# A change to a kernel

A Trainium2 kernel in raw Bass. Each change is traced through the code before it is run; then its result is given, and at the end why.

## The inputs

From the reference program:

~~~python
kernel_name = 'mk_adaln_ffn_d2_seqx_r4_2b4a86'
~~~

The reference program's inputs, by name, type and shape:

~~~text
x: float32 [2, 1024, 256]
fside_16xSxS_0: float32 [16, 1024, 1024]
cond_64: float32 [2, 64]
mask_BxS_bk0: bool [2, 1024]
L0_cond_g_in: float32 [256]
L0_cond_null_attn_bias: float32 [16]
L0_cond_Wq: float32 [256, 1024]
L0_cond_Wkv: float32 [256, 128]
L0_cond_Wo: float32 [1024, 256]
L0_cond_g_out: float32 [256]
L0_ffn_norm_weight: float32 [256]
L0_ffn_router_weight: float32 [16, 256]
L0_ffn_router_bias: float32 [16]
L0_ffn_fc1_weight: float32 [16, 1024, 256]
L0_ffn_fc1_bias: float32 [16, 1024]
L0_ffn_fc2_weight: float32 [16, 256, 1024]
L0_ffn_fc2_bias: float32 [16, 256]
L1_cond_wt: float32 [8, 256]
L1_cond_wg: float32 [8, 64]
L1_cond_w_gate: float32 [8, 256, 128]
L1_cond_w_up: float32 [8, 256, 128]
L1_cond_w_down: float32 [8, 128, 256]
L1_cond_sw_gate: float32 [256, 256]
L1_cond_sw_up: float32 [256, 256]
L1_cond_sw_down: float32 [256, 256]
L1_ffn_w_router: float32 [256, 8]
L1_ffn_w1: float32 [8, 256, 1024]
L1_ffn_b1: float32 [8, 1024]
L1_ffn_w2: float32 [8, 1024, 256]
L1_ffn_b2: float32 [8, 256]
~~~

## The kernel

This version passes the check below. Parts that the changes do not touch are left out, as marked.

~~~python
from contextlib import ExitStack
import concourse.bass as bass
from concourse import mybir
P = 128
F32 = mybir.dt.float32
I32 = mybir.dt.int32
U32 = mybir.dt.uint32
U8 = mybir.dt.uint8
F32R = mybir.dt.float32r
HIGH = -4096
ALU = mybir.AluOpType
ACT = mybir.ActivationFunctionType
# ... lines 13 to 42 left out
def done(n):
    return n + 1
def moe_kernel(nc, x, bias, cond, condT, mask, g_in, null_bias, wq, wkv, wo, g_out, norm_w, rw, rb,
               w1, b1, w2, b2, wt, wg, wgate, wup, wdown, wr, v1, c1, v2, c2, out, upto="end"):
    with ExitStack() as ctx:
# ... lines 48 to 176 left out
        def live_tiles(eng, name, on_tile, on_keys=None, after=None):
            nq, nk = eng.alloc_register(name + "_nq"), eng.alloc_register(name + "_nk")
            eng.reg_mov(nq, 0)
            eng.reg_mov(nk, 0)
            with eng.Fori(0, B) as b:
                first = eng.value_load(start[0:1, ds(b, 1)], min_val=0, max_val=QT)
                with eng.If(first < QT):
                    with eng.Fori(first, QT) as qt:
                        if on_tile:
                            on_tile(b, qt, eng.snap(nq))
                        if on_keys:
                            with eng.Fori(first, qt + 1) as kt:
                                on_keys(b, qt, kt, eng.snap(nq), eng.snap(nk))
                                eng.reg_add(nk, nk, 1)
                        if after:
                            after(b, qt, eng.snap(nq), eng.snap(nk))
                        eng.reg_add(nq, nq, 1)
            return nq
        with ExitStack() as ph:
# ... lines 196 to 205 left out
            PT = sb("PT", [P, 2, 4, P], into=ph)
# ... lines 207 to 212 left out
            st = sb("st", [P, 8, H], into=ph)
# ... lines 214 to 221 left out
            pT = ps("pT", [P, 2, 512], ph)
            pO = ps("pO", [P, 2, 512], ph)
            pt, pk, pv, pn = [pS[:, n] for n in range(4)]
            (q_proj, q_ready, null_done, q_step, bias_in, staged, comb_ready, bias_ready, s_done, sc_ready, k_step, p_ready,
             alpha_ready, t_done, pt_ready, pv_done, k_done, o_ready, ot_done, ot_ready, o_proj, q_done, f_step, f_root,
             row_turned, col_ready, lg_done, lg_row, lt_done, lt_kept, row_out, ot_high, dead_kept, dead_rows) = [sem("t_" + n) for n in (
                 "q_proj", "q_ready", "null_done", "q_step", "bias_in", "staged", "comb_ready", "bias_ready", "s_done",
                 "sc_ready", "k_step", "p_ready", "alpha_ready", "t_done", "pt_ready", "pv_done", "k_done", "o_ready",
# ... lines 230 to 232 left out
            KSTEP = 20
            NEGATED = (5, 9, 13, 16)
# ... lines 235 to 278 left out
            def keys_values_act(act):
                act.wait_ge(att_in, 16 * ATT_LOADS)
                act.activation(nv2[:], repeat(nv[:], 2), ACT.Copy).then_inc(nv2_ready, 1)
                act.wait_ge(nv2_turned, 1)
                act.activation(nv2T[:], pn[:, 0:P], ACT.Copy).then_inc(nv2_kept, 1)
                act.wait_ge(moments, 8)
                act.activation(mom[:, TMQ], mom[:, TMP], ACT.Sqrt).then_inc(rooted, 1)
                for half in range(2):
                    rows = slice(half * DH, (half + 1) * DH)
                    act.activation(nk2[rows, half:half + 1], nkT[rows, 0:1], ACT.Copy).then_inc(nk2_done, 1)
                def tile(b, qt, n):
                    act.wait_ge(xn_t, done(n + 1))
                    act.wait_ge(xn_kept, done(n))
                    for k in range(KD):
                        act.activation(xcol[:, k], pt[:, k * P:(k + 1) * P], ACT.Copy, scale=gcol[:, k:k + 1]).then_inc(xn_col, 1)
                    act.wait_ge(kv_done, n + 1)
                    act.activation(kT[:, ds(b * N + qt * P, P)], pk[:, 0:P], ACT.Copy).then_inc(kv_kept, 1)
                    act.activation(v_sb[:, ds(b * QT + qt, 1)].rearrange("p a d -> p (a d)"), pv[:, 0:DH],
                                   ACT.Copy).then_inc(kv_kept, 1)
# ... lines 298 to 322 left out
            with nc.Block() as block:
                @block.sync
                def _(sp):
                    for s in (bias_in, pv_done, bias_ready, row_out, k_step, k_done, q_done):
# ... lines 327 to 332 left out
                    def keys(b, qt, kt, nq, nk):
                        sp.wait_ge(bias_in, done(nk * 16))
                        sp.wait_ge(sc_ready, done(nk * 4))
                        sp.dma_start(bias_sb[:, ds(nk % 2, 1)].rearrange("p a h k -> p (a h) k"),
# ... lines 337 to 342 left out
                def _(pool):
# ... lines 344 to 346 left out
                    def keys(b, qt, kt, nq, nk):
                        pool.wait_ge(pv_done, done(nk * 4))
                        pool.wait_ge(bias_ready, done(nk * 4))
# ... lines 350 to 353 left out
                        pool.wait_ge(comb_ready, nk + 1)
                        pool.wait_ge(bias_in, done(nk * 16 + 16))
                        for g in range(4):
                            part = by_bank(bias_sb[:, ds(nk % 2, 1)].rearrange("p a h k -> p (a h) k"), g)
# ... lines 358 to 360 left out
                def _(pe):
# ... lines 362 to 374 left out
                    def turn_heads(n):
                        pe.wait_ge(o_ready, n + 1)
                        for c in range(FC):
                            ins = pe.transpose(pT[:, c // 4, (c % 4) * P:(c % 4 + 1) * P],
# ... lines 379 to 390 left out
                    def queries(b, qt, nq):
                        pe.wait_ge(xn_kept, done(projected))
                        for c in range(FC):
                            for k in range(KD):
                                ins = pe.matmul(pT[:, c // 4, (c % 4) * P:(c % 4 + 1) * P], wq_sb[:, k, c * P:(c + 1) * P],
                                                xnT[:, k, ds(b * N + qt * P, P)], start=(k == 0), stop=(k == KD - 1))
                        ins.then_inc(q_proj, 1)
                        pe.wait_ge(q_ready, nq * 2 + 2)
                        pe.wait_ge(f_step, nq * FSTEP + 1)
                        for c in range(FC):
                            ins = pe.matmul(pO[:, 0, 2 * c:2 * c + 2], qT[:, c], nk2[:], start=True, stop=True)
                        ins.then_inc(null_done, 1)
                    def keys(b, qt, kt, nq, nk):
                        pe.wait_ge(q_done, done(nq))
                        pe.wait_ge(staged, nk * 2 + 2)
                        for h in range(H):
                            at = (h % 2) * DH
                            ins = pe.matmul(pS[:, 2 * (h // 8) + h % 2, (h % 8 // 2) * P:(h % 8 // 2 + 1) * P],
                                            qT[at:at + DH, h // 2], kblk[at:at + DH, :], start=True, stop=True)
                            if h % 8 >= 6:
                                ins.then_inc(s_done, 1)
                        def turn(g):
                            pe.wait_ge(p_ready, nk * 16 + 4 * g + 4)
                            if g >= 2:
                                pe.wait_ge(pt_ready, nk * 4 + g - 1)
                            for i, h in enumerate(heads(g)):
                                ins = pe.transpose(pT[:, g % 2, i * P:(i + 1) * P], sc[:, h], ident[:])
                            ins.then_inc(t_done, 1)
                        def weigh(g):
                            pe.wait_ge(pt_ready, nk * 4 + g + 1)
                            for i, h in enumerate(heads(g)):
                                ins = pe.matmul(pO[:, h // 8, (h % 8) * DH:(h % 8 + 1) * DH], PT[:, g % 2, i], vblk[:],
                                                start=True, stop=True)
                            ins.then_inc(pv_done, 1)
                        turn(0)
                        for g in range(1, 4):
                            turn(g)
                            weigh(g - 1)
                        weigh(3)
                    def after(b, qt, nq, nk):
                        pe.wait_ge(sc_ready, done(nk * 4 + 4))
                        turn_row(nq)
                        turn_heads(nq + 1)
                        route(nq)
                        project(nq + 1)
                        turn_logits(nq)
                    tiles = pe.snap(live_tiles(pe, "pe_att", queries, keys, after))
                    turn_row(tiles)
                    route(tiles)
                    turn_logits(tiles)
                @block.scalar
                def _(act):
                    keys_values_act(act)
                    last = act.alloc_register("act_last")
                    act.reg_mov(last, T)
                    def root(n, at):
                        act.wait_ge(f_step, n * FSTEP + at)
                        act.activation(mv[:, 6:7], mv[:, 5:6], ACT.Sqrt).then_inc(f_root, 1)
                    def columns(n):
                        act.wait_ge(row_turned, n + 1)
                        act.activation(col[:].rearrange("p k t -> p (k t)"), pS[:, 0, 0:D], ACT.Copy).then_inc(col_ready, 1)
                    def rows_out(n, to, rows):
                        act.wait_ge(f_step, n * FSTEP + FSTEP)
                        act.dma_start(to, rows).then_inc(row_out, 16)
                    def dead_rows_out(n):
                        with act.If(n < 1):
                            act.wait_ge(f_step, FSTEP)
                            act.dma_start(table[0:B * N, 0:D].rearrange("(t p) d -> p t d", p=P),
                                          repeat(row[:], T)).then_inc(dead_rows, 16)
                    def dead_logits(n):
                        with act.If(n < 1):
                            act.wait_ge(lt_kept, 1)
                            act.activation(lg[:], repeat(lg_all[:, T], T), ACT.Copy).then_inc(dead_kept, 1)
                            act.wait_ge(q_done, done(1))
                            act.activation(LT[:].rearrange("e (t p) -> e t p", p=P), repeat(LT_all[:, B * N:], T),
                                           ACT.Copy).then_inc(dead_kept, 1)
                    def queries(b, qt, nq):
                        root(nq, 9)
                        act.wait_ge(q_proj, nq + 1)
                        for g in range(2):
                            act.activation(qT[:, 4 * g:4 * g + 4].rearrange("p c q -> p (c q)"), pT[:, g], ACT.Copy,
                                           scale=DH ** -0.5).then_inc(q_ready, 1)
                        root(nq, 22)
                        dead_rows_out(nq)
                    def keys(b, qt, kt, nq, nk):
                        def exps(g):
                            act.wait_ge(k_step, done(nk * KSTEP + NEGATED[g]))
# ... lines 478 to 494 stand in the diff
                        act.activation(OT[:, FC // 2:FC].rearrange("p c q -> p (c q)"), pT[:, 1], ACT.Copy).then_inc(ot_high, 1)
                        dead_logits(nq)
                        rows_out(nq, table[ds(act.snap(last) * P, P), 0:D], row[:])
                        act.reg_mov(last, b * QT + qt)
                    tiles = act.snap(live_tiles(act, "act_att", queries, keys, after))
                    root(tiles, 9)
                    root(tiles, 22)
                    columns(tiles)
                    dead_rows_out(tiles)
                    dead_logits(tiles)
                    rows_out(tiles, table[ds(act.snap(last) * P, P), 0:D], row[:])
                    act.wait_ge(dead_rows, 16)
                    act.wait_ge(row_out, done(16 * (tiles + 1)))
                    act.activation(held[:, 0:1], ones[:, 0:1], ACT.Copy)
                @block.vector
                def _(dve):
                    keys_values_dve(dve)
                    def moments_of(at, rows):
                        dve.bn_stats(st6[:], rows).then_inc(f_step, 1)
                        dve.wait_ge(f_step, at + 1)
                        dve.tensor_tensor(mv[:, 1:2], st6[:, 1:2], st6[:, 4:5], ALU.add).then_inc(f_step, 1)
                        dve.tensor_tensor(mv[:, 2:3], st6[:, 1:2], st6[:, 4:5], ALU.subtract).then_inc(f_step, 1)
                        dve.tensor_tensor(mv[:, 4:5], st6[:, 2:3], st6[:, 5:6], ALU.add).then_inc(f_step, 1)
                        dve.wait_ge(f_step, at + 4)
                        dve.tensor_scalar(mv[:, 0:1], mv[:, 1:2], 0.5, None, ALU.mult).then_inc(f_step, 1)
                        dve.tensor_tensor(mv[:, 3:4], mv[:, 2:3], mv[:, 2:3], ALU.mult).then_inc(f_step, 1)
                        dve.tensor_scalar(mv[:, 5:6], mv[:, 4:5], 1.0 / D, EPS, ALU.mult, ALU.add).then_inc(f_step, 1)
                        dve.wait_ge(f_step, at + 7)
                    last = dve.alloc_register("dve_last")
                    dve.reg_mov(last, T)
                    def turned(n):
                        dve.wait_ge(ot_done, 2 * n + 1)
                        dve.tensor_copy(OT[:, 0:FC // 2].rearrange("p c q -> p (c q)"), pT[:, 0]).then_inc(ot_ready, 1)
                    def norms(n, heads_done):
                        at = n * FSTEP
                        dve.wait_ge(o_proj, heads_done)
                        dve.tensor_copy(yr[:], pO[:, 0, 0:D]).then_inc(f_step, 1)
                        dve.wait_ge(f_step, at + 1)
                        moments_of(at + 1, yr[:])
                        dve.scalar_tensor_tensor(mv[:, 5:6], mv[:, 3:4], 0.25, mv[:, 5:6], ALU.mult, ALU.add).then_inc(f_step, 1)
                        dve.wait_ge(f_root, n * 2 + 1)
                        dve.reciprocal(mv[:, 7:8], mv[:, 6:7]).then_inc(f_step, 1)
                        dve.wait_ge(f_step, at + 10)
                        dve.tensor_scalar(yr[:], yr[:], mv[:, 0:1], mv[:, 7:8], ALU.subtract, ALU.mult).then_inc(f_step, 1)
                        dve.wait_ge(f_step, at + 11)
                        dve.tensor_tensor(yr[:], yr[:], go_b[:], ALU.mult).then_inc(f_step, 1)
                        dve.wait_ge(f_step, at + 12)
                        moments_of(at + 12, yr[:])
                        dve.tensor_tensor(mv[:, 4:5], mv[:, 0:1], mv[:, 0:1], ALU.mult).then_inc(f_step, 1)
                        dve.scalar_tensor_tensor(mv[:, 5:6], mv[:, 3:4], 0.25, mv[:, 5:6], ALU.mult, ALU.add).then_inc(f_step, 1)
                        dve.wait_ge(f_step, at + 21)
                        dve.tensor_tensor(mv[:, 5:6], mv[:, 5:6], mv[:, 4:5], ALU.add).then_inc(f_step, 1)
                        dve.wait_ge(f_root, n * 2 + 2)
                        dve.reciprocal(mv[:, 7:8], mv[:, 6:7]).then_inc(f_step, 1)
                        dve.wait_ge(f_step, at + 23)
                        dve.wait_ge(row_out, done(n * 16))
                        dve.scalar_tensor_tensor(row[:], yr[:], mv[:, 7:8], nw_b[:], ALU.mult, ALU.mult).then_inc(f_step, 1)
                    def router(n):
                        dve.wait_ge(lg_done, n + 1)
                        dve.tensor_tensor(lgr[:], pS[:, 1, 0:E0], rb_b[:], ALU.add).then_inc(lg_row, 1)
                    def keep(n):
                        tile = dve.snap(last)
                        dve.wait_ge(lg_row, n + 1)
                        dve.tensor_scalar(lg_all[:, ds(tile, 1)].rearrange("p a e -> p (a e)"), lgr[:], 1.0, None,
                                          ALU.mult).then_inc(lt_kept, 1)
                        dve.wait_ge(lt_done, n + 1)
                        dve.tensor_scalar(LT_all[:, ds(tile * P, P)], pS[0:E0, 2, 0:P], 1.0, None,
                                          ALU.mult).then_inc(q_done, 1)
                    dve.tensor_copy(pO[:, 0, 0:D], unseen[:]).then_inc(o_proj, 1)
                    def queries(b, qt, nq):
                        dve.wait_ge(ot_done, nq * 2 + 2)
                        dve.memset(st[:, LEN], 1.0).then_inc(q_step, 1)
                        dve.tensor_copy(O[:], repeat(nv[:], H)).then_inc(q_step, 1)
                        norms(nq, nq + 1)
                        dve.wait_ge(null_done, nq + 1)
                        dve.tensor_tensor(st[:, MAX], pO[:, 0, 0:H], nullb[:], ALU.add).then_inc(q_step, 1)
                    def keys(b, qt, kt, nq, nk):
                        at = nk * KSTEP
                        dve.wait_ge(q_step, nq * QSTEP + 3)
                        dve.wait_ge(k_done, done(nk * 2))
                        dve.wait_ge(k_step, done(at))
                        mine = [[by_bank(st[:, n], g) for n in range(8)] for g in range(4)]
                        def put(step, ins):
                            ins.then_inc(k_step, 1)
                        def add(g):
                            dve.wait_ge(bias_ready, done(nk * 4 + g + 1))
                            dve.wait_ge(s_done, nk * 4 + g + 1)
                            dve.tensor_tensor(by_bank(sc[:], g), pS[:, g].rearrange("p (i k) -> p i k", k=P),
                                              by_bank(bias_sb[:, ds(nk % 2, 1)].rearrange("p a h k -> p (a h) k"), g),
                                              ALU.add).then_inc(sc_ready, 1)
                        def largest(g, step):
                            dve.wait_ge(sc_ready, done(nk * 4 + g + 5))
                            put(step, dve.tensor_reduce(mine[g][TMAX], by_bank(sc[:], g), AX, ALU.max))
                        def joined(g, step, wait):
                            dve.wait_ge(k_step, done(at + wait))
                            put(step, dve.tensor_tensor(mine[g][TMAX], mine[g][TMAX], mine[g][MAX], ALU.max))
                        def shifts(g, step, wait):
                            dve.wait_ge(k_step, done(at + wait))
                            put(step, dve.tensor_tensor(mine[g][DIF], mine[g][MAX], mine[g][TMAX], ALU.subtract))
                            put(step + 1, dve.tensor_scalar(mine[g][NEG], mine[g][TMAX], -1.0, None, ALU.mult))
                        add(0)
                        largest(0, 1)
                        add(1)
                        joined(0, 2, 1)
                        largest(1, 3)
                        shifts(0, 4, 2)
                        add(2)
                        joined(1, 6, 3)
                        largest(2, 7)
                        shifts(1, 8, 6)
                        add(3)
                        joined(2, 10, 7)
                        largest(3, 11)
                        shifts(2, 12, 10)
                        joined(3, 14, 11)
# ... lines 610 to 618 stand in the diff
                            dve.wait_ge(pv_done, done(nk * 4 + 2 * half + 2))
                            mine = O[:, 8 * half:8 * half + 8].rearrange("p h d -> p (h d)")
                            dve.tensor_tensor(mine, mine, pO[:, half], ALU.add).then_inc(k_done, 1)
                    def after(b, qt, nq, nk):
                        dve.wait_ge(k_done, done(nk * 2))
                        dve.wait_ge(k_step, done(nk * KSTEP))
                        dve.reciprocal(st[:, RL], st[:, LEN]).then_inc(q_step, 1)
                        dve.wait_ge(q_step, nq * QSTEP + 4)
                        dve.tensor_tensor(O[:], O[:], bcast(st[:, RL], DH), ALU.mult).then_inc(o_ready, 1)
                        turned(nq + 1)
                        router(nq)
                        keep(nq)
                        dve.wait_ge(dead_kept, 2)
                        dve.wait_ge(dead_rows, 16)
                        dve.reg_mov(last, b * QT + qt)
                    tiles = dve.snap(live_tiles(dve, "dve_att", queries, keys, after))
                    norms(tiles, tiles + 1)
                    router(tiles)
                    keep(tiles)
                    dve.wait_ge(dead_kept, 2)
        if upto == "att":
            return
        att.close()
        with ExitStack() as picked:
            b1_sb = sb("b1_sb", [P, E0, FC], into=picked)
            b2_sb = sb("b2_sb", [P, E0, D], into=picked)
            with ExitStack() as ph:
                top = sb("top", [P, 2, T], into=ph)
                chunk = sb("chunk", [P, CAP // 8, CW], into=ph)
                best = sb("best", [P, CAP], into=ph)
                pick = sb("pick", [P, CAP], U32, into=ph)
                pickf = sb("pickf", [P, CAP], into=ph)
                lists = sb("lists", [E0, CPE, CAP], into=ph)
                merge = sb("merge", [E0, 2, CPE // 2, CAP], into=ph)
                least = sb("least", [E0, 1], into=ph)
                lowest = sb("lowest", [P, 1], into=ph)
                test = sb("test", [P, 2, CAP], into=ph)
                num = sb("num", [P, 8], into=ph)
                GREATER, EQUAL, LEFT, TAKEN, FIRST, BASE = range(6)
                place = sb("place", [P, 3, CAP], into=ph)
                hot = sb("hot", [P, E0, CAP], into=ph)
                pickT = sb("pickT", [P, P], into=ph)
                mineT = sb("mineT", [P, P], into=ph)
                same = sb("same", [P, P], into=ph)
                earlier = sb("earlier", [P, P], into=ph)
                spread = sb("spread", [E0, P], into=ph)
                slots = sb("slots", [P, CAP], into=ph)
                rank = sb("rank", [P, 1], into=ph)
                pr = ps("c_pr", [P, 4, 512], ph)
                pv = ps("c_pv", [P, 512], ph)
                pn = ps("c_pn", [P, 512], ph)
                soft, soft_exp, gates_out, step, e_in, chunk_in, lists_in, pe_step, c_step = [
                    sem(n) for n in ("soft", "soft_exp", "gates_out", "pick_step", "e_in", "chunk_in", "lists_in",
                                     "pe_step", "c_step")]
                SORTED = 2 * (CAP // 8) - 1
                table_steps = []
                with nc.Block() as block:
                    @block.sync
                    def _(sp):
                        sp.dma_start(chunk[:, 0], LT[:].rearrange("e (c k) -> e c k", c=CPE)).then_inc(chunk_in, 16)
                        sp.dma_start(b1_sb[:], b1).then_inc(e_in, 16)
                        sp.dma_start(b2_sb[:].rearrange("p e d -> p (e d)"), b2.partition_broadcast(P)).then_inc(e_in, 16)
                        sp.wait_ge(soft, 5)
                        sp.dma_start(table[0:B * N, D:ROW].rearrange("(t p) e -> p t e", p=P), lg[:]).then_inc(gates_out, 16)
                        sp.wait_ge(step, SORTED)
                        sp.dma_start(lists[:], best[:]).then_inc(lists_in, 16)
                        sp.wait_ge(lists_in, 16)
                        sp.wait_ge(gates_out, 16)
                        sp.wait_ge(e_in, 32)
                    @block.gpsimd
                    def _(pool):
                        pool.memset(spread[:], 0.0).then_inc(c_step, 1)
                        pool.affine_select(out=same[:].rearrange("p (e c) -> p e c", c=CPE), in_=ones[:].rearrange("p (e c) -> p e c", c=CPE),
                                           compare_op=ALU.is_ge, fill=0.0, base=0, pattern=[[-CPE, E0], [0, CPE]],
                                           channel_multiplier=1).then_inc(c_step, 1)
                        pool.wait_ge(c_step, 2)
                        pool.affine_select(out=same[:].rearrange("p (e c) -> p e c", c=CPE), in_=same[:].rearrange("p (e c) -> p e c", c=CPE),
                                           compare_op=ALU.is_ge, fill=0.0, base=CPE - 1, pattern=[[CPE, E0], [0, CPE]],
                                           channel_multiplier=-1).then_inc(c_step, 1)
                        pool.affine_select(out=spread[:].rearrange("p (e c) -> p e c", c=CPE), in_=spread[:].rearrange("p (e c) -> p e c", c=CPE),
                                           compare_op=ALU.not_equal, fill=1.0, base=0, pattern=[[-1, E0], [0, CPE]],
                                           channel_multiplier=1).then_inc(c_step, 1)
# ... lines 701 to 1024 left out
        class Logits:
# ... lines 1026 to 1068 left out
            def scalar(self, act, between=None):
                def keep(c):
                    act.wait_ge(self.lg_done, c + 1)
                    if c >= 2:
                        act.wait_ge(self.back, c - 1)
                    bias = 0.0 if self.cond_bias is None else self.cond_bias[:, c * CH // N:c * CH // N + 1]
                    act.activation(self.lT[:, c % 2], self.pl[0:E1, c % 2], ACT.Identity, bias=bias).then_inc(self.lt_ready, 1)
                for c in range(NCH):
                    act.wait_ge(self.turned, 2 * c + 1)
                    act.activation(x1T[:, 0, c * CH:(c + 1) * CH], self.pt[:, c % 2, 0], ACT.Copy).then_inc(self.low_ready, 1)
                    if c >= 1:
                        keep(c - 1)
                    if between:
                        between(c)
                keep(NCH - 1)
# ... lines 1084 to 1086 left out
        with ExitStack() as ph:
# ... lines 1088 to 1176 left out
            def gated_scalar(act):
                def keep(u, e, arrived):
                    act.wait_ge(cw_in[u], arrived)
                    act.activation(cparts[:, u, 0], cw[:, u], ACT.Copy).then_inc(w_kept, 1)
                def body(e, s, u, c, last):
                    act.wait_ge(up_done, s + 1)
                    act.wait_ge(lk_ready, s)
                    act.activation(ga[:], pG[:, c % 2], ACT.Copy).then_inc(ga_ready, 1)
                    if c == 1 and not last:
                        act.wait_ge(down_done, done(s))
                        keep(1 - u, e + 1, (s - (u * NCH + c)) * 6 + (48 if u == 0 else 96))
                    act.wait_ge(hid_ready, s + 1)
                    act.wait_ge(down_done, done(s))
                    act.activation(hidh[:, c % 2], hid[:, c % 2], ACT.Copy).then_inc(hi_ready, 1)
# ... lines 1191 to 1217 left out
            with nc.Block() as block:
# ... lines 1219 to 1313 left out
                def _(act):
                    act.wait_ge(cond_done, 1)
                    act.activation(cond_bias[:], pc[0:E1, 0:B], ACT.Copy).then_inc(cond_kept, 1)
                    act.wait_ge(cond_kept, 1)
                    def keep_high(c):
# ... lines 1319 to 1321 left out
                        act.activation(xparts[:, 0, :, at], x1T[:, :, at], ACT.Copy).then_inc(x_kept, 1)
                    act.wait_ge(cw_in[0], 48)
                    act.activation(cparts[:, 0, 0], cw[:, 0], ACT.Copy).then_inc(w_kept, 1)
# ... lines 1325 to 1347 left out
        def keep_high(act, e):
            act.wait_ge(w_in[e % RING], 32 * (W_ROUND + 1 + e // RING))
            act.activation(w1h[:, e % 2].rearrange("p k f -> p (k f)"),
                           w1_sb[:, e % RING].rearrange("p k f -> p (k f)"), ACT.Copy).then_inc(w_hi, 1)
            act.activation(w2h[:, e % 2].rearrange("p c d -> p (c d)"),
                           w2_sb[:, e % RING].rearrange("p c d -> p (c d)"), ACT.Copy).then_inc(w_hi, 1)
# ... lines 1354 to 1366 left out
        with ExitStack() as ph:
            before = sb("before", [P, P], into=ph)
# ... lines 1369 to 1390 left out
            with nc.Block() as block:
# ... lines 1392 to 1464 left out
                def _(act):
# ... lines 1466 to 1468 left out
                    for c in range(NCH):
                        for n in range(2):
                            act.wait_ge(b_ready, 2 * c + n + 1)
                            for t in range(TC * c, TC * c + TC):
                                ins = act.activation(Bv[:, t, n, 1], Bv[:, t, n, 2], ACT.Copy, scale=best2[:, n, t:t + 1])
# ... lines 1474 to 1490 left out
        with ExitStack() as ph:
# ... lines 1492 to 1520 left out
            with nc.Block() as block:
# ... lines 1522 to 1613 left out
                def _(act):
                    def columns(j):
                        act.wait_ge(turned, j + 1)
                        act.activation(xh[:], pX[:, :, 0:WIDE], ACT.Copy).then_inc(xh_ready, 1)
# ... lines 1618 to 1696 left out
~~~

## The check

Each version is built for the chip and then run in the instruction-level simulator with its race detector on. The run must end, and the outputs must be finite and agree with the reference within bounds. A version can fail by a data race, a semaphore race, a deadlock, NaN or inf, wrong values, a read of memory that it has not written, or a refusal by the build. The simulator fills memory that was never written with NaN and refuses most reads of bytes that still belong to an earlier tile.

## Change 1, to the kernel above

~~~diff
--- before.py
+++ after.py
@@ -478,17 +478,11 @@
                             for h in heads(g):
                                 act.activation(sc[:, h], sc[:, h], ACT.Exp, bias=st[:, NEG, h:h + 1],
                                                accum_out=st[:, RS, h:h + 1]).then_inc(p_ready, 1)
-                        def keep(g):
-                            act.wait_ge(t_done, nk * 4 + g + 1)
-                            if g >= 2:
-                                act.wait_ge(pv_done, done(nk * 4 + g - 1))
-                            act.activation(PT[:, g % 2].rearrange("p h q -> p (h q)"), pT[:, g % 2], ACT.Copy).then_inc(pt_ready, 1)
-                        exps(0)
-                        for g in range(1, 4):
+                        for g in range(3):
                             exps(g)
-                            keep(g - 1)
+                        act.wait_ge(k_step, done(nk * KSTEP + NEGATED[3]))
                         act.activation(st[:, ALPHA], st[:, DIF], ACT.Exp).then_inc(alpha_ready, 1)
-                        keep(3)
+                        exps(3)
                     def after(b, qt, nq, nk):
                         columns(nq)
                         act.wait_ge(ot_done, nq * 2 + 4)
@@ -610,9 +604,18 @@
                         shifts(3, 15, 14)
                         dve.wait_ge(k_step, done(at + 16))
                         put(17, dve.tensor_copy(st[:, MAX], st[:, TMAX]))
+                        def keep(g):
+                            dve.wait_ge(t_done, nk * 4 + g + 1)
+                            if g >= 2:
+                                dve.wait_ge(pv_done, done(nk * 4 + g - 1))
+                            dve.tensor_copy(PT[:, g % 2].rearrange("p h q -> p (h q)"), pT[:, g % 2]).then_inc(pt_ready, 1)
+                        keep(0)
+                        keep(1)
                         dve.wait_ge(alpha_ready, nk + 1)
                         put(18, dve.tensor_tensor(O[:], O[:], bcast(st[:, ALPHA], DH), ALU.mult))
                         put(19, dve.tensor_tensor(st[:, LEN], st[:, LEN], st[:, ALPHA], ALU.mult))
+                        keep(2)
+                        keep(3)
                         dve.wait_ge(k_step, done(at + 19))
                         put(20, dve.tensor_tensor(st[:, LEN], st[:, LEN], st[:, RS], ALU.add))
                         for half in range(2):
~~~

### Trace

**1. The diff, in order.**
- ACT `keys`: `keep(g)` goes, and with it ACT's waits on `t_done` and `pv_done`, its reads of both `pT` banks, its writes of `PT` and its `pt_ready` increments.
- ACT `keys`: the order becomes exps 0, 1, 2, a wait on `k_step`, the `ALPHA` activation with `alpha_ready`, then exps(3).
- DVE `keys`: a local `keep(g)` takes the same waits, with `tensor_copy` from `pT[:, g % 2]` to `PT[:, g % 2]` and `pt_ready`. keep(0) and keep(1) stand after put 17, and keep(2) and keep(3) after put 19.

**2. Operands and names.** `PT` is `[P, 2, 4, P]`, so one half viewed as `p (h q)` is `[128, 512]`. `pT[:, g % 2]` is `[128, 512]`, one bank. VectorE may read PSUM and write SBUF, and this copy has a single PSUM input. The inner `keep` is local to `keys`, so `after` still calls the outer `keep(n)` of the router. In ACT, no call of the removed `keep` remains in the printed `keys` or `after`.

**3. Can the new order lock up, first trip, nk = 0?** `k_step` carries one early increment from SP's opening loop, which `done` accounts for.
- ACT exps(0), (1), (2) wait for DVE steps 5, 9 and 13. DVE reaches step 17 without any wait on ACT's exponentials.
- `p_ready` reaches 4, so PE turn(0) runs and `t_done` = 1. `p_ready` reaches 8, so turn(1) runs and `t_done` = 2. PE then stands in weigh(0) for `pt_ready` 1.
- DVE keep(0) needs `t_done` 1 and raises `pt_ready` to 1. keep(1) needs `t_done` 2 and raises it to 2.
- DVE waits `alpha_ready` 1. ACT needs only exps(2) and step 16, both already reachable.
- PE weigh(0) gives `pv_done` 1 + 1. turn(2) needs `p_ready` 12 and `pt_ready` 1, giving `t_done` 3. weigh(1) needs `pt_ready` 2 and gives `pv_done` 1 + 2.
- turn(3) needs `p_ready` 16 from exps(3), which waits only for step 16, and `pt_ready` 2. `t_done` becomes 4.
- keep(2) needs `t_done` 3 and `pv_done` 2. keep(3) needs `t_done` 4 and `pv_done` 3. `pt_ready` ends at 4, and weigh(2) and weigh(3) finish.

Every wait is fed by something that does not stand behind it. At nk = 1 all targets rise by 4 (16 for `p_ready`, 20 for `k_step`), and a last trip at any nk has the same graph.

**4. Does `alpha_ready` still cover what DVE read under it?** Before, the `ALPHA` activation came after exps(3), so `alpha_ready` also vouched for all of `st[:, RS]`. Now exps(3) may still be writing `accum_out=st[:, RS, h:h + 1]` after `alpha_ready`. The reader is put 20, `st[:, LEN] + st[:, RS]`. It now stands behind keep(3), which waits `t_done, nk * 4 + 4`. That increment sits on the last transpose of turn(3), issued after PE's `pe.wait_ge(p_ready, nk * 16 + 4 * g + 4)`, which is nk*16 + 16, every exponential of the trip. The chain ACT, PE, DVE therefore orders the read after the last `RS` write.

**5. Is `DIF` complete when `ALPHA` is made?** The activation reads `DIF` of all heads. shifts(3, 15, 14) writes the last `DIF` at step 15 and `NEG` at 16. ACT waits `done(nk * KSTEP + NEGATED[3])`, that is 16 steps plus the early one. All `put` increments come from DVE's FIFO, and put 17 waits for 16, so the count cannot be met early. `ALPHA` was last read by puts 18 and 19 of the previous trip; DVE waits `k_step, done(at)` at the top of `keys`, so step 16 of this trip lies after those reads. No overwrite hazard remains.

**6. `pT`: is a bank rewritten under DVE's read?** turn(2) rewrites bank 0 after `pt_ready` nk*4 + 1, the increment of keep(0). turn(3) rewrites bank 1 after nk*4 + 2, keep(1). For the next trip's turn(0) and turn(1) the readers are keep(2) and keep(3); PE passed weigh(3), which waited `pt_ready` nk*4 + 4. `turn_heads` also follows weigh(3). While DVE reads bank 0, turn(1) may write bank 1; the Trainium skill's PSUM page makes a collision a matter of one bank and quadrant, and these are two banks. On the first trip ACT's read of `pT` in `queries` is closed by PE's `q_ready, nq * 2 + 2`.

**7. `PT`: is a half rewritten under a matmul?** keep(2) waits `pv_done, done(nk * 4 + 1)`, weigh(0) finished with half 0. keep(3) waits for weigh(1). keep(0) and keep(1) of the next trip come after DVE's own `pv_done, done(nk * 4 + 4)` at half = 1, so weigh(2) and weigh(3) are over. In the other direction weigh(g) waits `pt_ready` nk*4 + g + 1, attached to the copy itself.

**8. What did ACT lose with its waits?** Its next-trip exps write `sc` in place. They wait for `k_step`, behind DVE's new `add`, itself behind `k_done` and thus behind `pv_done` of all four groups; the transposes that read `sc` are finished. `RS` of the next trip is likewise behind put 20 through `k_step`. `qT` is rewritten after `q_proj, nq + 1`, from later matmuls of PE; the Trainium skill's TensorE page says MATMULs complete in program order, so earlier reads of `qT` are over. `OT` and `col` stay behind `ot_done` and `row_turned`.

**9. Same-engine hazards on DVE.** Put 18 writes `O` and put 19 `LEN`; two copies now follow, touching only `pT` and `PT`. `dve.wait_ge(k_step, done(at + 19))` still precedes put 20 and the additions to `O`, so no reliance on queue order is added. The Trainium skill's VectorE page warns that such a read needs a semaphore, and this wait is one.

**10. Semaphore counts.** In the printed code `pt_ready` has one incrementing engine, now DVE. `t_done` rises only on PE. `pv_done` has SP's early increment plus PE's; Pool waits `pv_done, done(nk * 4)` before staging, so at nk = 0 the early one precedes PE's, given that `staged` comes from the partly omitted staging code. DVE's existing waits on `pv_done` use the same numbering.

**11. Weighing.** The riskiest access is put 20's read of `RS`, since `alpha_ready` no longer covers group 3; keep(3)'s wait on `t_done` nk*4 + 4 closes it. Arithmetic is unchanged, being a copy on another engine. No fault was found in the printed lines; what remains is the unseen helper code, and the forecast is a pass.

Verdict before the run: it passes the check (chance of passing: 90 in 100).

### Result

The version passed the check. It also gave the right result on a Trainium2 chip.

## Why change 1 passed

A near version failed with a data race:

~~~text
RaceCondition: Single-core race (core 0)
READ(st) without proper synchronization with prior op WRITE(st) which is Activation instruction #36, but this READ is only synchronized with Activation instructions through #35.
Prior Instruction I-896 : ACT Activation wait:S[t_k_step]>=R[Activation_tmp_891] out=[dt.float32@sc_set+1152:[[2048, 128], [1, 128]], dt.float32@st_set+105:[[128, 128], [1, 1]]] in=[dt.float32@sc_set+1152:[[2048, 128], [1, 128]], dt.float32@st_set+57:[[128, 128], [1, 1]], 1, 0] func=ActivationFunctionType.Exp  update:S[t_p_ready]++1
[cut]
~~~

From that version to this one:

~~~diff
--- before.py
+++ after.py
@@ -615,8 +615,8 @@
                         put(18, dve.tensor_tensor(O[:], O[:], bcast(st[:, ALPHA], DH), ALU.mult))
                         put(19, dve.tensor_tensor(st[:, LEN], st[:, LEN], st[:, ALPHA], ALU.mult))
+                        keep(2)
+                        keep(3)
                         dve.wait_ge(k_step, done(at + 19))
                         put(20, dve.tensor_tensor(st[:, LEN], st[:, LEN], st[:, RS], ALU.add))
-                        keep(2)
-                        keep(3)
                         for half in range(2):
                             dve.wait_ge(pv_done, done(nk * 4 + 2 * half + 2))
~~~

The easiest break is the read of `st[:, RS]` in put 20. Moving `ALPHA` ahead of `exps(3)` means `alpha_ready` no longer vouches for group 3's `accum_out=st[:, RS, h:h + 1]`.

What now orders the read is `keep(3)`. It waits `t_done, nk * 4 + 4`, raised by the last transpose of `turn(3)`, which PE issues after waiting `p_ready` for nk*16 + 16. All sixteen exponentials of the trip are then complete before DVE reaches put 20.

The near version shows what that line prevents: its put 20 stood before `keep(2)` and `keep(3)`. `dve.wait_ge(k_step, done(at + 19))` covers DVE's own steps only. The message names an Exp write at `st_set+105`. With 16 heads per row of `st`, that is row 6, head 9; `sc_set+1152` is also head 9, the first head of group 3. The reader is not named, but it is likely put 20; instruction #35, the last one synchronized, is likely the `ALPHA` activation.

The rule, from the code and the message, is that a read of what another engine wrote, with no barrier between them, needs a wait whose increment lies behind the write. The move adds no cycle: `exps(3)` needs only step 16, already issued before `keep(0)`, and `keep(2)` and `keep(3)` wait on PE work that follows from `pt_ready` 1 and 2 of the trip.

The trace in hindsight. The forecast was right. Step 4 decided it: it found that `alpha_ready` lost group 3 of `RS` and closed the gap through `t_done`, `p_ready` and `keep(3)`, the very order whose absence made the near version race.

Step 3 is false in "At nk = 1 all targets rise by 4 (16 for `p_ready`, 20 for `k_step`)": `alpha_ready` is waited at `nk + 1` and rises by 1. Its conclusion about cycles is unaffected.

Step 10 rested partly on the left-out staging code for the order of SP's early `pv_done` increment; the simulator reported no semaphore race in its run. The chip's right result is one observation and proves no ordering by itself.

To carry over. When a signalling instruction is moved ahead of other writes on its engine, list every read that relied on its semaphore to cover those writes, and find for each a later wait whose chain contains the last write.
